# Graph-norm statistics chain moved from the start of the second phase to the end of the first, regrouped, with the W and M loads issued earlier

A Trainium2 kernel in raw Bass, reviewed for correctness before it was run.

## The reference

~~~python
import numpy as np
import jax
import jax.numpy as jnp
def _softmax(x, axis=-1):
    return jax.nn.softmax(x, axis=axis)
def _gelu(x):
    return jax.nn.gelu(x, approximate=True)
def _silu(x):
    return jax.nn.silu(x)
def _sigmoid(x):
    return jax.nn.sigmoid(x)
def _layernorm(x, axis=-1, eps=1e-05):
    m = jnp.mean(x, axis=axis, keepdims=True)
    v = jnp.var(x, axis=axis, keepdims=True)
    return (x - m) / jnp.sqrt(v + eps)
def _scatter_add(tgt, idx, src, axis=0):
    return tgt.at[idx].add(src)
def _segment_sum(src, seg, n):
    return jax.ops.segment_sum(src, seg, n)
kernel_name = 'mk_gnn_preln_d2_gnn_r64_19785d'
def setup_inputs(seed: int=0):
    np.random.seed(seed)
    _w = jnp.asarray
    def _rec_inputs():
        import jax
        import jax.numpy as jnp
        _gk = jax.random.key(seed)
        x = -0.0002117 + 1 * jax.random.normal(jax.random.fold_in(_gk, 1), (50000, 256), jnp.float32)
        src = jax.random.randint(jax.random.fold_in(_gk, 2), (12500,), 0, 50000, jnp.int32)
        dst = jnp.minimum((50000 * jax.random.uniform(jax.random.fold_in(_gk, 3), (12500,)) ** 2.0).astype(jnp.int32), 49999)
        _o = jnp.argsort(dst, stable=True)
        src = src[_o]
        dst = dst[_o]
        edge_attr_256 = -5.16925e-05 + 1.00005 * jax.random.normal(jax.random.fold_in(_gk, 13), (12500, 256), jnp.float32)
        return (x, src, dst, edge_attr_256)
    x, src, dst, edge_attr_256 = _rec_inputs()
    def _L0_gnn_setup():
        import jax, jax.numpy as jnp
        import numpy as np
        N_NODES = 100000
        N_EDGES = 6250
        C = 256
        NUM_GRAPHS = 64
        EPS = 1e-05
        key = jax.random.key(seed)
        ks = jax.random.split(key, 12)
        x = jax.random.normal(ks[0], (N_NODES, C), dtype=jnp.float32)
        edge_index = jax.random.randint(ks[1], (2, N_EDGES), 0, N_NODES, dtype=jnp.int32)
        edge_attr = jax.random.normal(ks[2], (N_EDGES, C), dtype=jnp.float32)
        batch = jnp.sort(jax.random.randint(ks[3], (N_NODES,), 0, NUM_GRAPHS, dtype=jnp.int32))
        s1 = 1.0 / np.sqrt(C)
        s2 = 1.0 / np.sqrt(2 * C)
        W1 = jax.random.normal(ks[4], (C, 2 * C), dtype=jnp.float32) * s1
        b1 = jnp.zeros((2 * C,), dtype=jnp.float32)
        bn_gamma = jnp.ones((2 * C,), dtype=jnp.float32)
        bn_beta = jnp.zeros((2 * C,), dtype=jnp.float32)
        W2 = jax.random.normal(ks[5], (2 * C, C), dtype=jnp.float32) * s2
        b2 = jnp.zeros((C,), dtype=jnp.float32)
        ln_w = jnp.ones((C,), dtype=jnp.float32)
        ln_b = jnp.zeros((C,), dtype=jnp.float32)
        gn_w = jnp.ones((C,), dtype=jnp.float32)
        gn_b = jnp.zeros((C,), dtype=jnp.float32)
        gn_ms = jnp.ones((C,), dtype=jnp.float32)
        return dict(x=x, edge_index=edge_index, edge_attr=edge_attr, batch=batch, W1=W1, b1=b1, bn_gamma=bn_gamma, bn_beta=bn_beta, W2=W2, b2=b2, ln_w=ln_w, ln_b=ln_b, gn_w=gn_w, gn_b=gn_b, gn_ms=gn_ms)
    _L0_gnn_all = _L0_gnn_setup()
    _L0_gnn_in = {k: v for k, v in _L0_gnn_all.items() if k in ('W1', 'b1', 'bn_gamma', 'bn_beta', 'W2', 'b2', 'ln_w', 'ln_b', 'gn_w', 'gn_b', 'gn_ms')}
    del _L0_gnn_all
    def _L1_gnn_setup():
        import jax, jax.numpy as jnp
        import numpy as np
        N_NODES = 10000
        N_EDGES = 5000
        D = 256
        key = jax.random.key(seed)
        k_x, k_w, k_m, k_s, k_d = jax.random.split(key, 5)
        x = jax.random.normal(k_x, (N_NODES, D), dtype=jnp.float32)
        W = jax.random.normal(k_w, (D, D), dtype=jnp.float32)
        M = jax.random.normal(k_m, (D, D), dtype=jnp.float32)
        edge_src = jax.random.randint(k_s, (N_EDGES,), 0, N_NODES, dtype=jnp.int64)
        edge_dst = jax.random.randint(k_d, (N_EDGES,), 0, N_NODES, dtype=jnp.int64)
        return {'x': x, 'W': W, 'M': M, 'edge_src': edge_src, 'edge_dst': edge_dst}
    _L1_gnn_all = _L1_gnn_setup()
    _L1_gnn_in = {k: v for k, v in _L1_gnn_all.items() if k in ('W', 'M')}
    del _L1_gnn_all
    return {'x': x, 'src': src, 'dst': dst, 'edge_attr_256': edge_attr_256, 'L0_gnn_W1': _L0_gnn_in['W1'], 'L0_gnn_b1': _L0_gnn_in['b1'], 'L0_gnn_bn_gamma': _L0_gnn_in['bn_gamma'], 'L0_gnn_bn_beta': _L0_gnn_in['bn_beta'], 'L0_gnn_W2': _L0_gnn_in['W2'], 'L0_gnn_b2': _L0_gnn_in['b2'], 'L0_gnn_ln_w': _L0_gnn_in['ln_w'], 'L0_gnn_ln_b': _L0_gnn_in['ln_b'], 'L0_gnn_gn_w': _L0_gnn_in['gn_w'], 'L0_gnn_gn_b': _L0_gnn_in['gn_b'], 'L0_gnn_gn_ms': _L0_gnn_in['gn_ms'], 'L1_gnn_W': _L1_gnn_in['W'], 'L1_gnn_M': _L1_gnn_in['M']}
def reference(x, src, dst, edge_attr_256, L0_gnn_W1, L0_gnn_b1, L0_gnn_bn_gamma, L0_gnn_bn_beta, L0_gnn_W2, L0_gnn_b2, L0_gnn_ln_w, L0_gnn_ln_b, L0_gnn_gn_w, L0_gnn_gn_b, L0_gnn_gn_ms, L1_gnn_W, L1_gnn_M):
    import jax
    import jax.numpy as jnp
    def _L0_gnn_ref(x, edge_index, edge_attr, batch, W1, b1, bn_gamma, bn_beta, W2, b2, ln_w, ln_b, gn_w, gn_b, gn_ms):
        import jax, jax.numpy as jnp
        import numpy as np
        N_NODES = 100000
        N_EDGES = 6250
        C = 256
        NUM_GRAPHS = 64
        EPS = 1e-05
        src, dst = (edge_index[0], edge_index[1])
        msg = jax.nn.relu(x[src] + edge_attr)
        agg = jnp.zeros_like(x).at[dst].add(msg)
        h = x + agg
        h = h @ W1 + b1
        mu = jnp.mean(h, axis=0)
        var = jnp.mean((h - mu) ** 2, axis=0)
        h = (h - mu) / jnp.sqrt(var + EPS) * bn_gamma + bn_beta
        h = jax.nn.relu(h) @ W2 + b2
        cnt = jax.ops.segment_sum(jnp.ones((h.shape[0],), h.dtype), batch, NUM_GRAPHS)
        denom = jnp.maximum(cnt, 1.0) * C
        mean_g = jax.ops.segment_sum(h.sum(axis=1), batch, NUM_GRAPHS) / denom
        h = h - mean_g[batch][:, None]
        var_g = jax.ops.segment_sum((h * h).sum(axis=1), batch, NUM_GRAPHS) / denom
        h = h * jax.lax.rsqrt(var_g + EPS)[batch][:, None] * ln_w + ln_b
        cnt_c = jnp.maximum(cnt, 1.0)[:, None]
        mean = jax.ops.segment_sum(h, batch, NUM_GRAPHS) / cnt_c
        out = h - mean[batch] * gn_ms
        var2 = jax.ops.segment_sum(out * out, batch, NUM_GRAPHS) / cnt_c
        out = out * jax.lax.rsqrt(var2 + EPS)[batch] * gn_w + gn_b
        out = jax.nn.relu(out)
        return x + out
    def _L1_gnn_ref(x, W, M, edge_src, edge_dst):
        import jax, jax.numpy as jnp
        import numpy as np
        N_NODES = 10000
        N_EDGES = 5000
        D = 256
        self_term = x @ W
        msg = x @ M
        agg = jax.ops.segment_sum(msg[edge_src], edge_dst, num_segments=x.shape[0])
        return jax.nn.relu(self_term + agg)
    edge_index = jnp.stack([src, dst])
    batch0 = jnp.zeros((50000,), jnp.int32)
    h = jnp.maximum(_layernorm(x, axis=-1), 0.0)
    x = x + _L0_gnn_ref(h, edge_index, edge_attr_256, batch0, L0_gnn_W1, L0_gnn_b1, L0_gnn_bn_gamma, L0_gnn_bn_beta, L0_gnn_W2, L0_gnn_b2, L0_gnn_ln_w, L0_gnn_ln_b, L0_gnn_gn_w, L0_gnn_gn_b, L0_gnn_gn_ms)
    h = jnp.maximum(_layernorm(x, axis=-1), 0.0)
    x = x + _L1_gnn_ref(h, L1_gnn_W, L1_gnn_M, src, dst)
    return x
_drawn_inputs = setup_inputs
def setup_inputs(seed=0):
    import zlib
    import numpy as np
    out = dict(_drawn_inputs(seed))
    spreads = {'L0_gnn_b1': (0.0, 2.0),
     'L0_gnn_bn_gamma': (1.0, 0.2),
     'L0_gnn_bn_beta': (0.0, 0.276),
     'L0_gnn_b2': (0.0, 0.573),
     'L0_gnn_ln_w': (1.0, 0.6),
     'L0_gnn_ln_b': (0.0, 0.767),
     'L0_gnn_gn_w': (1.0, 0.2),
     'L0_gnn_gn_b': (0.0, 0.1),
     'L0_gnn_gn_ms': (1.0, 0.2)}
    factors = {}
    for name, (base, spread) in spreads.items():
        noise = np.random.default_rng([zlib.crc32(name.encode()), seed]).standard_normal(out[name].shape)
        drawn = base * np.exp(spread * noise) if base else spread * noise
        out[name] = jnp.asarray(drawn.astype(out[name].dtype))
    for name, factor in factors.items():
        out[name] = (out[name] * factor).astype(out[name].dtype)
    return out
~~~

## The kernel before

This version passed the check below.

Parts that the change does not touch are left out, as marked.

~~~python
import concourse.bass as bass
from concourse import mybir
from contextlib import ExitStack
import math
FP32 = mybir.dt.float32
FP32R = mybir.dt.float32r
I32 = mybir.dt.int32
ALU = mybir.AluOpType
ACT = mybir.ActivationFunctionType
NODES, CH, HID, EDGES = 50000, 256, 512, 12500
P = 128
T = 4
GC = P * T
WHOLE = NODES // GC
NG = WHOLE + 1
LAST = (NODES - WHOLE * GC) // T
COLS = NG * T
UW, RU = 24, 8
KC = CH // P
HC = HID // P
EP = P - 1
ET = -(-EDGES // EP)
EREST = EDGES - EP * (ET - 1)
ST = -(-EDGES // P)
SREST = EDGES - P * (ST - 1)
NO_ROW = 1 << 20
EPS = 1e-5
CA = CH + 16
SQ = 32
QUADS = P // SQ
# ... lines 31 to 39 left out
def inside(at, n):
    return not is_int(at[0]) or 0 <= at[0] < n
def after(eng, sem, count):
    if not is_int(count) or count > 0:
        eng.wait_ge(sem, count)
def group_shape(k):
    return (LAST, T) if is_int(k) and k == NG - 1 else (P, T)
# ... lines 47 to 69 left out
GU, EU = 6, 6
EH = EU // 2
AHEAD = 9
LAST_IDS = 10
# ... lines 74 to 93 left out
def gnn_kernel(nc, x, src, dst, edge_attr, W1, b1, bn_gamma, bn_beta, W2, b2, ln_w, ln_b,
               gn_w, gn_b, gn_ms, W, M, out):
    sum_table = nc.dram_tensor("sum_table", (ET * P, CH), FP32, kind="Internal").ap()
    id_table = nc.dram_tensor("id_table", (P * COLS, 1), I32, kind="Internal").ap()
    dst_table = nc.dram_tensor("dst_table", (ET * P,), I32, kind="Internal").ap()
    sorted_src = nc.dram_tensor("sorted_src", (ST * P, 1), I32, kind="Internal").ap()
    sorted_dst = nc.dram_tensor("sorted_dst", (ST * P, 1), I32, kind="Internal").ap()
    sorted_attr = nc.dram_tensor("sorted_attr", (ST * P, CH), FP32, kind="Internal").ap()
    xy_table = nc.dram_tensor("xy_table", (NG, P, 2, T * CH), FP32, kind="Internal").ap()
    x1_table = nc.dram_tensor("x1_table", (NODES, CH), FP32, kind="Internal").ap()
    x1d_table = nc.dram_tensor("x1d_table", (ET * P, CH), FP32, kind="Internal").ap()
    ht_table = nc.dram_tensor("ht_table", (2, QUADS, SQ, KC, QUADS, P), FP32, kind="Internal").ap()
    with ExitStack() as ctx:
        def sb(name, shape, dt=FP32, scope=ctx, side="left"):
            size = 4 * math.prod(shape[1:])
            return scope.enter_context(nc.sbuf_tensor(name, shape, dt, side=side, align_bytes=512 if size >= 512 else 64))
        weights = ctx.enter_context(ExitStack())
        phase = []
        def sem(name):
            phase.append(nc.alloc_semaphore(name))
# ... lines 114 to 118 left out
        bank = [ctx.enter_context(nc.psum_tensor(f"bank{i}", [P, 512], FP32)) for i in range(2)]
        pair = [ctx.enter_context(nc.psum_tensor(f"pair{i}", [P, 2, 512], FP32)) for i in range(3)]
# ... lines 121 to 130 left out
        WM = sb("WM", [P, 2, KC, CH])
# ... lines 132 to 155 left out
        SC = 8
        CW = ST * P // SC
# ... lines 158 to 222 left out
        G, B = bank[0], (bank[1], pair[2][:, 1, :])
        tot_ps = pair[0][:, 0, 0:CH]
        GH = 3
# ... lines 226 to 271 left out
            e_bc = sb("e_bc", [P, EU, P], I32, scope=scope)
            e_sel = sb("e_sel", [P, EU, P], scope=scope)
            est6 = sb("est6", [P, EU, 2, 6], scope=scope)
            emv = sb("emv", [P, EU, 2, 2], scope=scope)
            esd = sb("esd", [P, EU, 2], scope=scope)
            esr = sb("esr", [P, EU, 2], scope=scope)
            er = sb("er", [P, EU, 2], scope=scope)
            enb = sb("enb", [P, EU, 2], scope=scope)
        def turn_over(pe, target, times):
            for _ in range(times):
                pe.matmul(target, ident[:], W1s[:, 0, :], start=True, stop=True)
        c0 = sem("c0")
        d_copied = sem("d_copied")
        d_made = sem("d_made")
        t_made = sem("t_made")
        wt_made = sem("wt_made")
        q_made = sem("q_made")
        var_made = sem("var_made")
        sdev_made = sem("sdev_made")
        N = float(NODES)
        bn_ready = sem("bn_ready")
        sums_made = sem("sums_made")
        NU = 4
        AU = 2
        KEPT = 2 * NU
        MOST = NG - 7
# ... lines 298 to 333 left out
        HIGH_BY_ACT = (0, 2)
# ... lines 335 to 342 left out
        with ExitStack() as scope, nc.Block() as block:
# ... lines 344 to 350 left out
            WT = r32[:].rearrange("p a b -> p (a b)")[:, 2 * CH:2 * CH + KC * HID].rearrange(
# ... lines 352 to 498 left out
            def _(pool):
# ... lines 500 to 503 left out
                def edge(t):
# ... lines 505 to 507 left out
                    pool.indirect_dma_start(e_s[:, s, :], None, x[:, :],
                                            bass.IndirectOffsetOnAxis(ap=index[:, t, 0:1], axis=0),
                                            bounds_check=NODES - 1, oob_is_err=False).then_inc(sd_in[s], 16)
                    pool.indirect_dma_start(e_d[:, s, :], None, x[:, :],
                                            bass.IndirectOffsetOnAxis(ap=index[:, t, 1:2], axis=0),
                                            bounds_check=NODES - 1, oob_is_err=False).then_inc(sd_in[s], 16)
                    if 2 <= t < ET - LAST_IDS + 2:
                        place_id(t - 2)
# ... lines 516 to 530 left out
                with pool.If(pool.value_load(unsorted[0:1, 0:1], min_val=0, max_val=1) > 0):
# ... lines 532 to 541 left out
                    for c in range(SC):
# ... lines 543 to 545 left out
                        pool.dma_start(chunk_i[:, 0:n], dst[c * CW:c * CW + n].rearrange(
                            "(a n) -> a n", a=1).broadcast_to([P, n])).then_inc(chunk_loaded, 16)
                    pool.wait_ge(places_made, 1)
                    def move(t, n):
# ... lines 550 to 609 left out
            def _(act):
                def group(at):
                    one = back(at, 1)
                    if inside(one, NG):
# ... lines 614 to 618 left out
                        act.activation(sd[0:p, s, 0:n], mv[0:p, s, 0:n, 1], ACT.Sqrt,
                                       bias=eps[0:p, :]).then_inc(sd_done, 1)
                    two = back(at, 2)
                    if inside(two, NG):
# ... lines 623 to 641 left out
                def edge(at):
# ... lines 643 to 655 left out
                    if inside(one, ET):
# ... lines 657 to 660 left out
                        act.activation(esd[:, s, :], emv[:, s, :, 1], ACT.Sqrt,
                                       bias=eps[:]).then_inc(esd_done, 1)
                    two = back(at, 2)
                    if inside(two, ET):
# ... lines 665 to 671 left out
                        act.activation(e_hd[:, s, 0:CH], e_d[:, s, :], ACT.Relu,
                                       bias=enb[:, s, 1:2], scale=er[:, s, 1:2]).then_inc(ehn_done, 1)
                act.wait_ge(pads, 1)
                full = EP * (ET - 1)
# ... lines 676 to 774 left out
                act.activation(sums[:, 1:2], G[:, CH + 1 + P:CH + 2 + P], ACT.Copy,
                               scale=1.0 / N).then_inc(d_copied, 1)
                for k in range(2):
                    for piece in norm(k):
                        piece()
                act.wait_ge(var_made, 1)
                act.activation(small[:, 4, :], small[:, 3, :], ACT.Sqrt, bias=eps[:]).then_inc(sdev_made, 1)
                keep_high(0)
                act.wait_ge(bn_ready, 1)
                first_step()
                for k in range(1, NG + 2):
                    step(k)
            @block.vector
            def _(dve):
                def group(at):
                    if inside(at, NG):
                        k = at[0]
                        s, used = ring(at, GU)
                        p, n = group_shape(k)
                        dve.wait_ge(x_in[s], 16 * (used + 1))
                        for j in range(n):
                            last = dve.bn_stats(st6[0:p, s, j, :], xr[0:p, s, j, :])
                        last.then_inc(st_done, 1)
                    two = back(at, 2)
                    if inside(two, NG):
# ... lines 800 to 802 left out
                        dve.wait_ge(sd_done, k + 1)
                        dve.reciprocal(rstd[0:p, bass.ds(k * T, n)], sd[0:p, s, 0:n]).then_inc(rc_done, 1)
                    one = back(at, 1)
                    if inside(one, NG):
# ... lines 807 to 812 left out
                        for j in range(n):
                            last = dve.bn_aggr(mv[0:p, s, j, :], st6[0:p, s, j, :])
                        last.then_inc(var_done, 1)
                    if inside(two, NG):
# ... lines 817 to 823 left out
                def edge(at):
# ... lines 825 to 831 left out
                    if inside(two, ET):
# ... lines 833 to 835 left out
                        after(dve, ehn_done, t - EU + 1)
                        dve.reciprocal(esr[:, s, :], esd[:, s, :]).then_inc(erc_done, 1)
                    one = back(at, 1)
                    if inside(one, ET):
# ... lines 840 to 843 left out
                        dve.bn_aggr(emv[:, s, 0, :], est6[:, s, 0, :])
                        dve.bn_aggr(emv[:, s, 1, :], est6[:, s, 1, :]).then_inc(evar_done, 1)
                    if inside(two, ET):
                        t = two[0]
# ... lines 848 to 900 left out
                dve.wait_ge(falls_turned, 1)
                dve.reduce_max(any_fall[:], pair[1][0:1, 1, 0:ET], axis=mybir.AxisListType.X).then_inc(falls_made, 1)
                dve.wait_ge(falls_made, 3)
                dve.tensor_copy(unsorted[:], any_fall[:]).then_inc(flag_made, 1)
                dve.wait_ge(flag_made, 1)
                with dve.If(dve.value_load(unsorted[0:1, 0:1], min_val=0, max_val=1) > 0):
# ... lines 907 to 913 left out
                    for c in range(SC):
# ... lines 915 to 917 left out
                        dve.wait_ge(chunk_loaded, 16 * (c + 1))
                        dve.tensor_scalar(keys[:, 0:n], chunk_i[:, 0:n], 16384.0, None, ALU.mult).then_inc(chunk_made, 1)
                        dve.wait_ge(chunk_made, c + 1)
                        with dve.Fori(0, ST) as t:
# ... lines 922 to 949 left out
                dve.memset(prev_last[:, 0:1], -1.0)
                dve.tensor_copy(prev_last[:, 1:ET], pair[1][:, 1, 0:ET - 1]).then_inc(idx_chain, 1)
                dve.wait_ge(idx_chain, 1)
                dve.tensor_copy(index[:, :, 0], src_f[:])
# ... lines 954 to 967 left out
                dve.tensor_copy(index[:, :, 3], edge_id[:])
                dve.tensor_scalar(real_edge[:], dst_f[:], float(NODES), 2.0, ALU.is_lt, ALU.mult).then_inc(idx_chain, 1)
                dve.wait_ge(idx_chain, 6)
                dve.memset(er_factor[:, :, 0], 1.0)
# ... lines 972 to 1034 left out
                def stats(k, c):
# ... lines 1036 to 1041 left out
                    if c == KC - 1:
                        one.then_inc(yst_done, 1)
                def most(k):
                    if k in (MOST + 3, MOST + 5):
                        c = (k - MOST - 3) // 2
                        dve.wait_ge(yst_done, MOST)
                        dve.bn_aggr(y_parts[:, c, 0, :], yst[:, c, 0:MOST, :].rearrange("p a b -> p (a b)"))
                def high(k, m):
# ... lines 1050 to 1055 left out
                def low(k, m):
# ... lines 1057 to 1064 left out
                    dve.tensor_tensor(rL[:, k % 2, m, 0:n], r32[:, m, 0:n], rH[:, k % 2, m, 0:n].bitcast(FP32),
                                      ALU.subtract).then_inc(rl_kept, 1)
                def first_step():
                    keep_low(0)
# ... lines 1069 to 1083 left out
                def step(k):
# ... lines 1085 to 1096 left out
                    most(k)
                count = [0]
                def link(ins):
                    count[0] += 1
                    ins.then_inc(c0, 1)
                    dve.wait_ge(c0, count[0])
                dve.wait_ge(d_copied, 1)
                for o, g, f in ((0, 0, 1.0), (P, P, 2.0), (3 * P, CH + 1, 1.0)):
# ... lines 1105 to 1111 left out
                for j in range(KC):
                    last = dve.tensor_tensor(WT[:, j, :], W1s[:, j, :], pair[0][:, j, :], ALU.mult)
                last.then_inc(wt_made, 1)
                add(0)
                dve.wait_ge(q_made, 1)
                link(dve.tensor_copy(small[:, 0:2, :], pair[1][:, 0, 0:8].rearrange("p (a b) -> p a b", a=2)))
                zq, zm = small[:, 0, :], small[:, 1, :]
                link(dve.tensor_tensor(small[:, 2, :], zm, zm, ALU.mult))
                link(dve.tensor_tensor(small[:, 2, :], zq, small[:, 2, :], ALU.subtract))
                dve.tensor_scalar(small[:, 3, :], small[:, 2, :], 0.0, None, ALU.max).then_inc(var_made, 1)
                link(dve.tensor_tensor(small[:, 5, :], zm, b1v, ALU.add))
                link(dve.tensor_tensor(small[:, 5, :], b1v, small[:, 5, :], ALU.subtract))
                dve.wait_ge(sdev_made, 1)
                link(dve.reciprocal(small[:, 6, :], small[:, 4, :]))
                link(dve.tensor_tensor(bnA[:], small[:, 6, :], gammav, ALU.mult))
                link(dve.tensor_tensor(small[:, 7, :], bnA[:], small[:, 5, :], ALU.mult))
                dve.tensor_tensor(bnC[:], small[:, 7, :], betav, ALU.add).then_inc(bn_ready, 1)
                first_step()
                for k in range(1, NG + 2):
                    step(k)
            @block.tensor
            def _(pe):
                pe.wait_ge(consts, 1)
                pe.matmul(G[:, :], zeros[:, 0:P], zeros[:, 0:512], start=True, stop=False, skip_group_check=True)
                for b in B:
                    pe.matmul(b[:, :], zeros[:, 0:P], zeros[:, 0:512], start=True, stop=False, skip_group_check=True)
                pe.wait_ge(ones_made, 1)
                def add(o, a, b):
                    return pe.matmul(o, a, b, start=False, stop=False, skip_group_check=True)
                def group(at):
                    at = back(at, 3)
                    if not inside(at, NG):
                        return
# ... lines 1145 to 1170 left out
                pe.wait_ge(falls_made, 2)
                pe.transpose(pair[1][0:1, 1, 0:ET], falls[:, P:P + 1], ident[0:ET, 0:ET]).then_inc(falls_turned, 1)
                pe.wait_ge(falls_made, 3)
                pe.wait_ge(rows_float, 1)
# ... lines 1175 to 1181 left out
                pe.wait_ge(vec_loaded, 16 * 9)
                pe.transpose(pair[2][:, 0, 0:24], vec_rows[:], ident[0:24, 0:24]).then_inc(vec_turned, 1)
                pe.matmul(G[:, 0:4], zeros[:, 0:P], zeros[:, 0:4], start=False, stop=True, skip_group_check=True)
                for b in B:
# ... lines 1186 to 1235 left out
                for o in range(KC):
                    for l in range(KC):
                        last = pe.matmul(pair[0][:, o, :], Dm[:, l * CH + o * P:l * CH + o * P + P],
                                         W1s[:, l, :], start=l == 0, stop=l == KC - 1)
                last.then_inc(t_made, 1)
                for m in range(HC):
                    for l in range(KC):
                        pe.matmul(pair[1][:, 0, 4 + m:5 + m], W1s[:, l, m * P:m * P + P], mh[:, l:l + 1],
                                  start=l == 0, stop=l == KC - 1)
                pe.wait_ge(wt_made, 1)
                for m in range(HC):
                    for l in range(KC):
                        last = pe.matmul(pair[1][:, 0, m:m + 1], WT[:, l, m * P:m * P + P], ones[:],
                                         start=l == 0, stop=l == KC - 1)
                last.then_inc(q_made, 1)
                turn(0)
                pe.wait_ge(var_made, 1)
                for k in range(NG + 1):
                    step(k)
        weights.close()
        next_phase()
        c1 = sem("c1")
        mu_in = sem("mu_in")
        mu_made = sem("mu_made")
        vg_in = sem("vg_in")
        vg_made = sem("vg_made")
        v1_made = sem("v1_made")
        s1_made = sem("s1_made")
        v2_made = sem("v2_made")
        s2_made = sem("s2_made")
        gn_ready = sem("gn_ready")
        mu, vg = pair[0][:, 0, 0:1], pair[0][:, 1, 0:1]
        row = [small[:, i, 0:2] for i in range(16)]
        RL = 12
        OL = 4
        TURNED = (NG - 4, NG - 2)
        LEAD = 10
        ALL = NG
        def skipped(s):
            return 1 if s < KEPT else 0
        w_loaded = sem("w_loaded")
        xy_in = [sem(f"xy_in{s}") for s in range(RL)]
        x1_out = [sem(f"x1_out{s}") for s in range(RU)]
        o_out = [sem(f"o_out{s}") for s in range(OL)]
        xd_out = [sem(f"xd_out{s}") for s in range(RU)]
# ... lines 1281 to 1294 left out
        XS = 56
        XU = 28
        LATE = 36
        XH = 7
        FOUR = 4
# ... lines 1300 to 1325 left out
        with ExitStack() as scope, nc.Block() as block:
# ... lines 1327 to 1372 left out
            def _(sp):
# ... lines 1374 to 1395 left out
                        sp.wait_ge(x1_done, k + 1)
                        sp.dma_start(group_rows(x1_table, k), x1r[0:p, s, 0:n, :]).then_inc(x1_out[s], 16)
                    ahead = back(at, -LEAD)
                    if not is_int(ahead[0]) or ahead[0] >= RL:
                        load(ahead)
                    late = back(at, 8)
                    if inside(late, NG):
                        k = late[0]
                        s, _ = ring(late, OL)
                        p, n = group_shape(k)
                        sp.wait_ge(o_done, k + 1)
                        sp.dma_start(group_rows(out, k), orr[0:p, s, 0:n, :]).then_inc(o_out[s], 16)
                for k in range(KEPT, RL):
                    load((k, k, 0, UW))
                sp.dma_start(Ws, W.rearrange("(k p) n -> p k n", p=P)).then_inc(w_loaded, 16)
                sp.dma_start(Ms, M.rearrange("(k p) n -> p k n", p=P)).then_inc(w_loaded, 16)
                def edge_step(at):
                    t = at[0]
                    s, _ = ring(at, XH)
                    after(sp, sel4_done, t - XH + 1)
                    sp.nop(nofuse=True)
                    sp.dma_start(e_bc[:, s, :], dst_columns(t)).then_inc(bc4_in[s], 16)
                    load_targets(back(at, -2))
                def load_targets(at):
                    if not inside(at, ET):
                        return
                    t = at[0]
                    s, _ = ring(at, XU)
# ... lines 1424 to 1442 left out
            def _(pool):
# ... lines 1444 to 1476 left out
                def gather(t):
# ... lines 1478 to 1480 left out
                    pool.indirect_dma_start(source_rows(t), None, x1_table[:, :],
                                            bass.IndirectOffsetOnAxis(ap=index[:, t, 0:1], axis=0),
                                            bounds_check=NODES - 1, oob_is_err=False).then_inc(s4_in[s // FOUR], 16)
                def scatter(t):
                    s = t % XU
# ... lines 1486 to 1501 left out
            def _(act):
                def step(at):
                    if inside(at, NG):
# ... lines 1505 to 1511 left out
                        for c in range(KC):
                            last = act.activation(gr[:, f, c, 0:m], y[:, c, 0:m], ACT.Relu,
                                                  bias=gnQ[:, c:c + 1], scale=gnP[:, c:c + 1])
                        last.then_inc(g_done, 1)
                    three = back(at, 3)
                    if inside(three, NG):
# ... lines 1518 to 1521 left out
                        after(act, rc3_done, k - RU + 1)
                        act.activation(sd[0:p, s, 0:n], mv[0:p, s, 0:n, 1], ACT.Sqrt,
                                       bias=eps[0:p, :]).then_inc(sd3_done, 1)
                    six = back(at, 6)
                    if inside(six, NG):
# ... lines 1527 to 1531 left out
                        for c in range(KC):
                            last = act.activation(h1T[:, s, c, 0:n], pair[1][:, c, 0:n], ACT.Copy)
                        last.then_inc(h1t_kept, 1)
                    four = back(at, 4)
                    if inside(four, NG):
                        k = four[0]
                        s, _ = ring(four, RU)
                        f, _ = ring(four, 2)
                        p, n = group_shape(k)
                        act.wait_ge(nb3_done, k + 1)
                        after(act, h1t_made, k - 1)
                        for j in range(n):
                            last = act.activation(h1r[0:p, f, j, :], x1r[0:p, s, j, :], ACT.Relu,
                                                  bias=n3[0:p, s, j:j + 1], scale=r3[0:p, s, j:j + 1])
                        last.then_inc(h1_done, 1)
                act.wait_ge(v1_made, 1)
                act.activation(row[4], row[3], ACT.Sqrt, bias=eps[:]).then_inc(s1_made, 1)
                act.wait_ge(v2_made, 1)
                act.activation(row[10], row[9], ACT.Sqrt, bias=eps[:]).then_inc(s2_made, 1)
                act.wait_ge(gn_ready, 1)
                def edge_step(at):
                    one = back(at, 1)
                    if inside(one, ET):
                        t = one[0]
                        s, _ = ring(one, XU)
                        act.wait_ge(var4_done, t + 1)
                        after(act, rc4_done, t - XU + 1)
                        act.activation(esd[:, s, :], emv[:, s, :, 1], ACT.Sqrt, bias=eps[:]).then_inc(sd4_done, 1)
                    four = back(at, 4)
                    if inside(four, ET):
                        t = four[0]
                        s, _ = ring(four, XH)
# ... lines 1564 to 1568 left out
                    if inside(two, ET):
# ... lines 1570 to 1575 left out
                        act.activation(e_hs[:, h, :], source_rows(t), ACT.Relu,
                                       bias=enb[:, s, 0:1], scale=er[:, s, 0:1])
                        act.activation(e_hd[:, h, :], e_d[:, s, :], ACT.Relu,
                                       bias=enb[:, s, 1:2], scale=er[:, s, 1:2]).then_inc(hn4_done, 1)
                for k in range(NG + 5):
                    step((k, k % UW, k // UW, UW))
# ... lines 1582 to 1589 left out
            def _(dve):
                def step(at):
                    one = back(at, 1)
                    if inside(one, NG):
# ... lines 1594 to 1604 left out
                        dve.tensor_tensor(flat(x1r[:, b, :, :], p, n), flat(xh, p, n),
                                          flat(pair[0][:, :, :], p, n), ALU.add).then_inc(x1_done, 1)
                    four = back(at, 4)
                    if inside(four, NG):
# ... lines 1609 to 1612 left out
                        after(dve, h1_done, k - RU + 1)
                        dve.reciprocal(r3[0:p, s, 0:n], sd[0:p, s, 0:n]).then_inc(rc3_done, 1)
                    two = back(at, 2)
                    if inside(two, NG):
# ... lines 1617 to 1632 left out
                    if inside(three, NG):
# ... lines 1634 to 1639 left out
                        for j in range(n):
                            last = dve.bn_aggr(mv[0:p, s, j, :], st6[0:p, s, j, :])
                        last.then_inc(var3_done, 1)
                    seven = back(at, 7)
                    if inside(seven, NG):
                        k = seven[0]
                        s, used = ring(seven, OL)
                        b, _ = ring(seven, RU)
                        p, n = group_shape(k)
                        dve.wait_ge(u_made, k + 1)
                        after(dve, o_out[s], 16 * used)
                        dve.scalar_tensor_tensor(out=flat(orr[:, s, :, :], p, n), in0=flat(u_pair(k)[:, :, :], p, n),
                                                 scalar=0.0, in1=flat(x1r[:, b, :, :], p, n),
                                                 op0=ALU.max, op1=ALU.add).then_inc(o_done, 1)
                count = [0]
                def link(ins):
                    count[0] += 1
                    ins.then_inc(c1, 1)
                    dve.wait_ge(c1, count[0])
                for c in range(KC):
                    last = dve.bn_aggr(y_parts[:, c, 1, :], yst[:, c, MOST:NG, :].rearrange("p a b -> p (a b)"))
                E, V = ymv[:, :, 0], ymv[:, :, 1]
                early = MOST * GC / NODES
                link(last)
                link(dve.tensor_tensor(row[13], y_parts[:, :, 0, 0], y_parts[:, :, 1, 0], ALU.subtract))
                dve.scalar_tensor_tensor(out=E, in0=row[13], scalar=early, in1=y_parts[:, :, 1, 0],
                                         op0=ALU.mult, op1=ALU.add).then_inc(mu_in, 1)
                dve.scalar_tensor_tensor(out=row[13], in0=row[13], scalar=early * (1 - early), in1=row[13],
                                         op0=ALU.mult, op1=ALU.mult)
                link(dve.tensor_scalar(row[14], y_parts[:, :, 0, 1], early, None, ALU.mult))
                link(dve.scalar_tensor_tensor(out=row[14], in0=y_parts[:, :, 1, 1], scalar=1 - early, in1=row[14],
                                              op0=ALU.mult, op1=ALU.add))
                link(dve.tensor_tensor(V, row[14], row[13], ALU.add))
                dve.wait_ge(mu_in, 1)
                dve.wait_ge(mu_made, 1)
                link(dve.tensor_copy(row[15], mu.broadcast_to([P, 2])))
                link(dve.tensor_tensor(row[0], E, row[15], ALU.subtract))
                link(dve.tensor_tensor(row[1], row[0], row[0], ALU.mult))
                dve.tensor_tensor(row[2], row[1], V, ALU.add).then_inc(vg_in, 1)
                dve.wait_ge(vg_made, 1)
                dve.tensor_copy(row[3], vg.broadcast_to([P, 2])).then_inc(v1_made, 1)
                dve.wait_ge(s1_made, 1)
                link(dve.reciprocal(row[5], row[4]))
                link(dve.tensor_tensor(row[5], row[5], lnwv, ALU.mult))
                link(dve.tensor_tensor(row[6], row[0], row[5], ALU.mult))
                link(dve.tensor_tensor(row[6], row[6], lnbv, ALU.add))
                link(dve.tensor_tensor(row[7], row[6], gnmsv, ALU.mult))
                link(dve.tensor_tensor(row[8], row[6], row[7], ALU.subtract))
                link(dve.tensor_tensor(row[8], row[8], row[8], ALU.mult))
                link(dve.tensor_tensor(row[9], row[5], row[5], ALU.mult))
                link(dve.tensor_tensor(row[9], row[9], V, ALU.mult))
                dve.tensor_tensor(row[9], row[9], row[8], ALU.add).then_inc(v2_made, 1)
                link(dve.tensor_tensor(row[11], row[15], row[5], ALU.mult))
                link(dve.tensor_tensor(row[11], lnbv, row[11], ALU.subtract))
                link(dve.tensor_tensor(row[11], row[11], row[7], ALU.subtract))
                dve.wait_ge(s2_made, 1)
                link(dve.reciprocal(row[12], row[10]))
                link(dve.tensor_tensor(row[12], row[12], gnwv, ALU.mult))
                link(dve.tensor_tensor(gnP[:], row[5], row[12], ALU.mult))
                link(dve.tensor_tensor(row[11], row[11], row[12], ALU.mult))
                dve.tensor_tensor(gnQ[:], row[11], gnbv, ALU.add).then_inc(gn_ready, 1)
                def edge_step(at):
                    if inside(at, ET):
                        t = at[0]
                        s, used = ring(at, XU)
                        dve.wait_ge(d4_in[s // FOUR], 16 * (FOUR * used + in_quartet(t, ET)))
                        dve.wait_ge(s4_in[t % XS // FOUR], 16 * (FOUR * (t // XS) + in_quartet(t, ET)))
                        dve.bn_stats(est6[:, s, 0, :], source_rows(t))
                        dve.bn_stats(est6[:, s, 1, :], e_d[:, s, :]).then_inc(st4_done, 1)
                    two = back(at, 2)
                    if inside(two, ET):
                        t = two[0]
                        s, _ = ring(two, XU)
                        dve.wait_ge(sd4_done, t + 1)
                        after(dve, hn4_done, t - XU + 1)
                        dve.reciprocal(er[:, s, :], esd[:, s, :]).then_inc(rc4_done, 1)
                    one = back(at, 1)
                    if inside(one, ET):
# ... lines 1718 to 1721 left out
                        dve.nop(nofuse=True)
                        dve.bn_aggr(emv[:, s, 0, :], est6[:, s, 0, :])
                        dve.bn_aggr(emv[:, s, 1, :], est6[:, s, 1, :]).then_inc(var4_done, 1)
                    if inside(two, ET):
                        t = two[0]
# ... lines 1727 to 1734 left out
                        after(dve, sum4_kept, t - XH + 1)
                        dve.tensor_scalar(e_sel[:, h, :], e_bc[:, h, :], own_key[:, bass.ds(t, 1)], None, ALU.is_equal)
                        dve.tensor_scalar(e_go[:, h, :], e_bc[:, h, :], prev_last[:, bass.ds(t, 1)], None,
                                          ALU.is_equal).then_inc(sel4_done, 1)
# ... lines 1739 to 1773 left out
            def _(pe):
                def step(at):
                    if inside(at, NG):
# ... lines 1777 to 1781 left out
                        for j in range(n):
                            for c in range(KC):
                                last = pe.transpose(tile_of(pair[0], j)[0:p, c * P:(c + 1) * P],
                                                    gr[:, s, c, j * p:j * p + p], ident[:])
                        last.then_inc(gt_made, 1)
# ... lines 1787 to 1789 left out
                    if inside(five, NG):
# ... lines 1791 to 1795 left out
                        for c in range(KC):
                            for j in range(n):
                                last = pe.transpose(pair[1][:, c, j * p:j * p + p],
                                                    h1r[0:p, s, j, c * P:(c + 1) * P], ident[0:p, 0:p])
                        last.then_inc(h1t_made, 1)
                    six = back(at, 6)
                    if inside(six, NG):
# ... lines 1803 to 1805 left out
                        if is_int(k) and k == 0:
                            pe.wait_ge(w_loaded, 32)
                        pe.wait_ge(h1t_kept, k + 1)
                        if k == NG - 4 and k in TURNED:
                            pe.wait_ge(x1_done, NG)
                        elif k > NG - 4 and TURNED:
                            pe.wait_ge(o_done, k - 1)
                        else:
                            after(pe, o_done, k)
                        for j in range(n):
                            for c in range(KC):
                                last = pe.matmul(tile_of(u_pair(k), j)[0:p, :], h1T[:, s, c, j * p:j * p + p],
                                                 Ws[:, c, :], start=c == 0, stop=c == KC - 1)
                        last.then_inc(u_made, 1)
                pe.wait_ge(mu_in, 1)
                for c in range(KC):
                    last = pe.matmul(mu, mean_of[:], ymv[:, c, 0:1], start=c == 0, stop=c == KC - 1)
                last.then_inc(mu_made, 1)
                pe.wait_ge(vg_in, 1)
                for c in range(KC):
                    last = pe.matmul(vg, mean_of[:], row[2][:, c:c + 1], start=c == 0, stop=c == KC - 1)
                last.then_inc(vg_made, 1)
                pe.wait_ge(v1_made, 1)
                turn_over(pe, bank[0][:, :], 4)
                def edge_step(at):
                    three = back(at, 3)
                    if inside(three, ET):
                        t = three[0]
                        s, _ = ring(three, XH)
                        pe.wait_ge(hn4_done, t + 1)
                        pe.wait_ge(sel4_done, t + 1)
                        after(pe, sum4_kept, t - 1)
                        for c in range(KC):
                            last = pe.matmul(sT_ps[ring(three, 2)[0]][:, c * P:(c + 1) * P], e_hs[:, s, c * P:(c + 1) * P],
                                             e_sel[:, s, :], start=True, stop=True)
# ... lines 1841 to 1849 left out
                    if inside(five, ET):
# ... lines 1851 to 1855 left out
                        if t < 2:
                            pe.wait_ge(o_done, NG - 1)
                        parts = [(e_hT[:, s, c, :], Ws[:, c, :]) for c in range(KC)]
                        parts += [(e_sT(s, c), Ms[:, c, :]) for c in range(KC)]
                        for i, (a, w) in enumerate(parts):
                            last = pe.matmul(u_ps[ring(five, 2)[0]], a, w,
# ... lines 1862 to 1867 left out
_INS = ['x', 'src', 'dst', 'edge_attr_256', 'L0_gnn_W1', 'L0_gnn_b1', 'L0_gnn_bn_gamma', 'L0_gnn_bn_beta',
        'L0_gnn_W2', 'L0_gnn_b2', 'L0_gnn_ln_w', 'L0_gnn_ln_b', 'L0_gnn_gn_w', 'L0_gnn_gn_b', 'L0_gnn_gn_ms',
        'L1_gnn_W', 'L1_gnn_M']
def kernel(**inputs):
# ... lines 1872 to 1877 left out
    for name in _INS:
        a = _np.ascontiguousarray(inputs[name])
        arrays[f"in_{name}"] = a
        args.append(nc.dram_tensor(f"in_{name}", a.shape, _mybir.dt.from_np(a.dtype), kind="ExternalInput").ap())
    out = nc.dram_tensor("out", (NODES, CH), _mybir.dt.float32, kind="ExternalOutput").ap()
# ... lines 1883 to 1886 left out
~~~

## The change

The chain that turns the per-channel statistics of y into the scale gnP and offset gnQ now runs at the tail of the first block, right after the last bn_stats, so the second phase can start its groups at once. Terms that need neither the mean nor the variance (1 - gn_ms, ln_w squared, ln_w squared times V) are computed while TensorE or ScalarE is busy, and fewer operations wait on their predecessor. In the second phase SP issues the loads of W and M ahead of the prefetched xy groups.

~~~diff
--- before.py
+++ after.py
@@ -280,8 +280,19 @@
         def turn_over(pe, target, times):
             for _ in range(times):
                 pe.matmul(target, ident[:], W1s[:, 0, :], start=True, stop=True)
         c0 = sem("c0")
+        c1 = sem("c1")
+        mu_in = sem("mu_in")
+        mu_made = sem("mu_made")
+        vg_in = sem("vg_in")
+        vg_made = sem("vg_made")
+        v1_made = sem("v1_made")
+        s1_made = sem("s1_made")
+        v2_made = sem("v2_made")
+        s2_made = sem("s2_made")
+        mu, vg = pair[0][:, 0, 0:1], pair[0][:, 1, 0:1]
+        gn = [small[:, i, 0:2] for i in range(16)]
         d_copied = sem("d_copied")
         d_made = sem("d_made")
         t_made = sem("t_made")
         wt_made = sem("wt_made")
@@ -783,8 +794,12 @@
                 act.wait_ge(bn_ready, 1)
                 first_step()
                 for k in range(1, NG + 2):
                     step(k)
+                act.wait_ge(v1_made, 1)
+                act.activation(gn[4], gn[3], ACT.Sqrt, bias=eps[:]).then_inc(s1_made, 1)
+                act.wait_ge(v2_made, 1)
+                act.activation(gn[10], gn[9], ACT.Sqrt, bias=eps[:]).then_inc(s2_made, 1)
             @block.vector
             def _(dve):
                 def group(at):
                     if inside(at, NG):
@@ -1128,8 +1143,61 @@
                 dve.tensor_tensor(bnC[:], small[:, 7, :], betav, ALU.add).then_inc(bn_ready, 1)
                 first_step()
                 for k in range(1, NG + 2):
                     step(k)
+                count2 = [0]
+                def link2(ins):
+                    count2[0] += 1
+                    ins.then_inc(c1, 1)
+                    dve.wait_ge(c1, count2[0])
+                dve.wait_ge(yst_done, NG)
+                for c in range(KC):
+                    last = dve.bn_aggr(y_parts[:, c, 1, :], yst[:, c, MOST:NG, :].rearrange("p a b -> p (a b)"))
+                E, V = ymv[:, :, 0], ymv[:, :, 1]
+                early = MOST * GC / NODES
+                link2(last)
+                link2(dve.tensor_tensor(gn[13], y_parts[:, :, 0, 0], y_parts[:, :, 1, 0], ALU.subtract))
+                dve.scalar_tensor_tensor(out=E, in0=gn[13], scalar=early, in1=y_parts[:, :, 1, 0],
+                                         op0=ALU.mult, op1=ALU.add).then_inc(mu_in, 1)
+                dve.scalar_tensor_tensor(out=gn[12], in0=gn[13], scalar=early * (1 - early), in1=gn[13],
+                                         op0=ALU.mult, op1=ALU.mult)
+                dve.tensor_scalar(gn[7], gnmsv, -1.0, 1.0, ALU.mult, ALU.add)
+                dve.tensor_tensor(gn[9], lnwv, lnwv, ALU.mult)
+                link2(dve.tensor_scalar(gn[14], y_parts[:, :, 0, 1], early, None, ALU.mult))
+                link2(dve.scalar_tensor_tensor(out=gn[14], in0=y_parts[:, :, 1, 1], scalar=1 - early, in1=gn[14],
+                                               op0=ALU.mult, op1=ALU.add))
+                link2(dve.tensor_tensor(V, gn[14], gn[12], ALU.add))
+                dve.tensor_tensor(gn[9], gn[9], V, ALU.mult)
+                dve.wait_ge(mu_in, 1)
+                dve.wait_ge(mu_made, 1)
+                dve.tensor_copy(gn[15], mu.broadcast_to([P, 2]))
+                link2(dve.tensor_tensor(gn[0], E, mu.broadcast_to([P, 2]), ALU.subtract))
+                link2(dve.tensor_tensor(gn[1], gn[0], gn[0], ALU.mult))
+                dve.tensor_tensor(gn[2], gn[1], V, ALU.add).then_inc(vg_in, 1)
+                link2(dve.tensor_tensor(gn[6], gn[0], lnwv, ALU.mult))
+                dve.wait_ge(vg_made, 1)
+                dve.tensor_copy(gn[3], vg.broadcast_to([P, 2])).then_inc(v1_made, 1)
+                dve.wait_ge(s1_made, 1)
+                link2(dve.reciprocal(gn[4], gn[4]))
+                dve.tensor_tensor(gn[5], gn[4], lnwv, ALU.mult)
+                dve.scalar_tensor_tensor(out=gn[9], in0=gn[9], scalar=gn[4][:, 0:1], in1=gn[4],
+                                         op0=ALU.mult, op1=ALU.mult)
+                link2(dve.scalar_tensor_tensor(out=gn[6], in0=gn[6], scalar=gn[4][:, 0:1], in1=lnbv,
+                                               op0=ALU.mult, op1=ALU.add))
+                link2(dve.tensor_tensor(gn[8], gn[6], gn[7], ALU.mult))
+                link2(dve.tensor_tensor(gn[1], gn[8], gn[8], ALU.mult))
+                dve.tensor_tensor(gn[9], gn[9], gn[1], ALU.add).then_inc(v2_made, 1)
+                dve.tensor_tensor(gn[12], gn[6], gnmsv, ALU.mult)
+                link2(dve.tensor_tensor(gn[11], gn[15], gn[5], ALU.mult))
+                link2(dve.tensor_tensor(gn[11], lnbv, gn[11], ALU.subtract))
+                link2(dve.tensor_tensor(gn[11], gn[11], gn[12], ALU.subtract))
+                dve.tensor_tensor(gn[11], gn[11], gnwv, ALU.mult)
+                link2(dve.tensor_tensor(gn[5], gn[5], gnwv, ALU.mult))
+                dve.wait_ge(s2_made, 1)
+                link2(dve.reciprocal(gn[10], gn[10]))
+                dve.tensor_tensor(gnP[:], gn[5], gn[10], ALU.mult)
+                link2(dve.tensor_tensor(gn[11], gn[11], gn[10], ALU.mult))
+                dve.tensor_tensor(gnQ[:], gn[11], gnbv, ALU.add)
             @block.tensor
             def _(pe):
                 pe.wait_ge(consts, 1)
                 pe.matmul(G[:, :], zeros[:, 0:P], zeros[:, 0:512], start=True, stop=False, skip_group_check=True)
@@ -1251,22 +1319,18 @@
                 turn(0)
                 pe.wait_ge(var_made, 1)
                 for k in range(NG + 1):
                     step(k)
+                pe.wait_ge(mu_in, 1)
+                for c in range(KC):
+                    last = pe.matmul(mu, mean_of[:], ymv[:, c, 0:1], start=c == 0, stop=c == KC - 1)
+                last.then_inc(mu_made, 1)
+                pe.wait_ge(vg_in, 1)
+                for c in range(KC):
+                    last = pe.matmul(vg, mean_of[:], gn[2][:, c:c + 1], start=c == 0, stop=c == KC - 1)
+                last.then_inc(vg_made, 1)
         weights.close()
         next_phase()
-        c1 = sem("c1")
-        mu_in = sem("mu_in")
-        mu_made = sem("mu_made")
-        vg_in = sem("vg_in")
-        vg_made = sem("vg_made")
-        v1_made = sem("v1_made")
-        s1_made = sem("s1_made")
-        v2_made = sem("v2_made")
-        s2_made = sem("s2_made")
-        gn_ready = sem("gn_ready")
-        mu, vg = pair[0][:, 0, 0:1], pair[0][:, 1, 0:1]
-        row = [small[:, i, 0:2] for i in range(16)]
         RL = 12
         OL = 4
         TURNED = (NG - 4, NG - 2)
         LEAD = 10
@@ -1404,12 +1468,12 @@
                         s, _ = ring(late, OL)
                         p, n = group_shape(k)
                         sp.wait_ge(o_done, k + 1)
                         sp.dma_start(group_rows(out, k), orr[0:p, s, 0:n, :]).then_inc(o_out[s], 16)
+                sp.dma_start(Ws, W.rearrange("(k p) n -> p k n", p=P)).then_inc(w_loaded, 16)
+                sp.dma_start(Ms, M.rearrange("(k p) n -> p k n", p=P)).then_inc(w_loaded, 16)
                 for k in range(KEPT, RL):
                     load((k, k, 0, UW))
-                sp.dma_start(Ws, W.rearrange("(k p) n -> p k n", p=P)).then_inc(w_loaded, 16)
-                sp.dma_start(Ms, M.rearrange("(k p) n -> p k n", p=P)).then_inc(w_loaded, 16)
                 def edge_step(at):
                     t = at[0]
                     s, _ = ring(at, XH)
                     after(sp, sel4_done, t - XH + 1)
@@ -1543,13 +1607,8 @@
                         for j in range(n):
                             last = act.activation(h1r[0:p, f, j, :], x1r[0:p, s, j, :], ACT.Relu,
                                                   bias=n3[0:p, s, j:j + 1], scale=r3[0:p, s, j:j + 1])
                         last.then_inc(h1_done, 1)
-                act.wait_ge(v1_made, 1)
-                act.activation(row[4], row[3], ACT.Sqrt, bias=eps[:]).then_inc(s1_made, 1)
-                act.wait_ge(v2_made, 1)
-                act.activation(row[10], row[9], ACT.Sqrt, bias=eps[:]).then_inc(s2_made, 1)
-                act.wait_ge(gn_ready, 1)
                 def edge_step(at):
                     one = back(at, 1)
                     if inside(one, ET):
                         t = one[0]
@@ -1650,55 +1709,8 @@
                         after(dve, o_out[s], 16 * used)
                         dve.scalar_tensor_tensor(out=flat(orr[:, s, :, :], p, n), in0=flat(u_pair(k)[:, :, :], p, n),
                                                  scalar=0.0, in1=flat(x1r[:, b, :, :], p, n),
                                                  op0=ALU.max, op1=ALU.add).then_inc(o_done, 1)
-                count = [0]
-                def link(ins):
-                    count[0] += 1
-                    ins.then_inc(c1, 1)
-                    dve.wait_ge(c1, count[0])
-                for c in range(KC):
-                    last = dve.bn_aggr(y_parts[:, c, 1, :], yst[:, c, MOST:NG, :].rearrange("p a b -> p (a b)"))
-                E, V = ymv[:, :, 0], ymv[:, :, 1]
-                early = MOST * GC / NODES
-                link(last)
-                link(dve.tensor_tensor(row[13], y_parts[:, :, 0, 0], y_parts[:, :, 1, 0], ALU.subtract))
-                dve.scalar_tensor_tensor(out=E, in0=row[13], scalar=early, in1=y_parts[:, :, 1, 0],
-                                         op0=ALU.mult, op1=ALU.add).then_inc(mu_in, 1)
-                dve.scalar_tensor_tensor(out=row[13], in0=row[13], scalar=early * (1 - early), in1=row[13],
-                                         op0=ALU.mult, op1=ALU.mult)
-                link(dve.tensor_scalar(row[14], y_parts[:, :, 0, 1], early, None, ALU.mult))
-                link(dve.scalar_tensor_tensor(out=row[14], in0=y_parts[:, :, 1, 1], scalar=1 - early, in1=row[14],
-                                              op0=ALU.mult, op1=ALU.add))
-                link(dve.tensor_tensor(V, row[14], row[13], ALU.add))
-                dve.wait_ge(mu_in, 1)
-                dve.wait_ge(mu_made, 1)
-                link(dve.tensor_copy(row[15], mu.broadcast_to([P, 2])))
-                link(dve.tensor_tensor(row[0], E, row[15], ALU.subtract))
-                link(dve.tensor_tensor(row[1], row[0], row[0], ALU.mult))
-                dve.tensor_tensor(row[2], row[1], V, ALU.add).then_inc(vg_in, 1)
-                dve.wait_ge(vg_made, 1)
-                dve.tensor_copy(row[3], vg.broadcast_to([P, 2])).then_inc(v1_made, 1)
-                dve.wait_ge(s1_made, 1)
-                link(dve.reciprocal(row[5], row[4]))
-                link(dve.tensor_tensor(row[5], row[5], lnwv, ALU.mult))
-                link(dve.tensor_tensor(row[6], row[0], row[5], ALU.mult))
-                link(dve.tensor_tensor(row[6], row[6], lnbv, ALU.add))
-                link(dve.tensor_tensor(row[7], row[6], gnmsv, ALU.mult))
-                link(dve.tensor_tensor(row[8], row[6], row[7], ALU.subtract))
-                link(dve.tensor_tensor(row[8], row[8], row[8], ALU.mult))
-                link(dve.tensor_tensor(row[9], row[5], row[5], ALU.mult))
-                link(dve.tensor_tensor(row[9], row[9], V, ALU.mult))
-                dve.tensor_tensor(row[9], row[9], row[8], ALU.add).then_inc(v2_made, 1)
-                link(dve.tensor_tensor(row[11], row[15], row[5], ALU.mult))
-                link(dve.tensor_tensor(row[11], lnbv, row[11], ALU.subtract))
-                link(dve.tensor_tensor(row[11], row[11], row[7], ALU.subtract))
-                dve.wait_ge(s2_made, 1)
-                link(dve.reciprocal(row[12], row[10]))
-                link(dve.tensor_tensor(row[12], row[12], gnwv, ALU.mult))
-                link(dve.tensor_tensor(gnP[:], row[5], row[12], ALU.mult))
-                link(dve.tensor_tensor(row[11], row[11], row[12], ALU.mult))
-                dve.tensor_tensor(gnQ[:], row[11], gnbv, ALU.add).then_inc(gn_ready, 1)
                 def edge_step(at):
                     if inside(at, ET):
                         t = at[0]
                         s, used = ring(at, XU)
@@ -1816,17 +1828,8 @@
                             for c in range(KC):
                                 last = pe.matmul(tile_of(u_pair(k), j)[0:p, :], h1T[:, s, c, j * p:j * p + p],
                                                  Ws[:, c, :], start=c == 0, stop=c == KC - 1)
                         last.then_inc(u_made, 1)
-                pe.wait_ge(mu_in, 1)
-                for c in range(KC):
-                    last = pe.matmul(mu, mean_of[:], ymv[:, c, 0:1], start=c == 0, stop=c == KC - 1)
-                last.then_inc(mu_made, 1)
-                pe.wait_ge(vg_in, 1)
-                for c in range(KC):
-                    last = pe.matmul(vg, mean_of[:], row[2][:, c:c + 1], start=c == 0, stop=c == KC - 1)
-                last.then_inc(vg_made, 1)
-                pe.wait_ge(v1_made, 1)
                 turn_over(pe, bank[0][:, :], 4)
                 def edge_step(at):
                     three = back(at, 3)
                     if inside(three, ET):
~~~

## The check

The check is the build for the chip, then a run in the instruction-level simulator with its race detector on. The run must end, and the outputs must be finite and agree with the reference within bounds. The ways it can end:

A. it passes
B. a data race: two accesses to the same memory (SBUF, PSUM or DRAM) that nothing orders, a PSUM bank conflict among them
C. a semaphore race: a wait that different increments can meet, or an increment or clear that is not ordered with a wait and can change what the wait sees
D. deadlock or hang: instructions wait on each other for ever, whether the build finds the cycle, the simulator stops, or the run times out
E. NaN or inf turns up in an output or on the way
F. wrong values: finite, but they differ from the reference by more than the check allows
G. a read of memory that was never written or still holds another tile's data, or an access out of bounds
H. the build refuses the kernel: no space, an operand or instruction that the hardware rules do not allow, or a check of the builder such as low-precision accumulation
I. the chip stops the program with an error

## The review, before the run

**VectorE chain.** The VectorE page of the Trainium skill says that program order alone does not make a same-engine read-after-write safe. Every unlinked result must therefore be followed by a completed wait on a later VectorE operation before it is read, unless a wait on its own increment, an explicit drain or the block boundary orders the two.
- `gn[12]`, `gn[7]` and the first `gn[9]` are covered by the `link2` on `gn[14]`.
- `gn[9] * V` and `gn[15]` are covered by the `link2` on `gn[0]`.
- `gn[5]` and the third `gn[9]` are covered by the `link2` on the updated `gn[6]`.
- The reused `gn[12]` is covered by the first `link2` on `gn[11]`.
- `gn[11] * gnwv` is covered by the `link2` on `gn[5]`.
- `E` has its own `dve.wait_ge(mu_in, 1)`.

No uncovered read was found.

**Cross-engine order.**
- `gn[2]` reaches PE through `vg_in`, and `vg` returns through `vg_made`.
- `gn[3]` and `gn[4]` go through `v1_made` and `s1_made`; `gn[9]` and `gn[10]` go through `v2_made` and `s2_made`.
- The in-place reciprocals of `gn[4]` and `gn[10]` follow those waits.
- Each of these semaphores gets exactly one increment, and `c1` is incremented and awaited only by VectorE. There is no cycle: each engine reaches the tail after its own step loop.

**Reuse of `small`.** The batch-norm chain used rows 0 to 7. ScalarE read row 3 and wrote row 4 before `sdev_made`, which VectorE awaited. VectorE read row 4 before `bn_ready`, which ScalarE awaited. In the code shown, the chain leaves its results in separate tensors `bnA` and `bnC`.

**`yst_done`.** It is incremented once per group, at `c == KC - 1`, which gives NG = 98 in all. `dve.wait_ge(yst_done, NG)` is reachable because the stats all sit in earlier steps of the same engine. `most` fills `y_parts[:, c, 0, :]` at k = 94 and 96, before the tail.

**PSUM, the place of least trust.** `mu` and `vg` lie in `pair[0]`, and a block boundary no longer separates them from the step loop.
- The code of `step` is not shown, so the contents of `pair[0]` in the last trips must be inferred.
- If it holds the transposed input or the hidden product, its readers finished before PE could issue the last y matmul, so PE itself is ordered.
- If it holds y, `mu_in` orders only what precedes the last stats. That includes the ScalarE evacuation if bn_stats reads the SBUF copy. It does not if VectorE reads PSUM separately.
- y must carry b2, so evacuation before the stats is the likely form. `turn(0)` after the wait on `wt_made` also fits `pair[0]` as the transpose target.
- `mu` and `vg` use different banks, and both groups open with `start=c == 0`.

**Phase boundary.** `gnQ` now has no increment and `gn_ready` is gone, so ScalarE relies on the end of the block. The passing version relied on the same boundary: its second block read `yst` with no wait after the first block's bn_stats.

**Second phase.**
- Without the `v1_made` wait, `turn_over(pe, bank[0][:, :], 4)` starts earlier. That wait ordered it only after the chain, which wrote neither `W1s` nor `bank[0]`. PE still runs it before its steps.
- The two weight DMAs still total 32 for `pe.wait_ge(w_loaded, 32)`, and their destination is unchanged.

**Algebra.**
- `gn[8]` = g6·(1 − gn_ms) equals the old row6 − row7.
- The variance term is ln_w²·V·r², with one factor r taken from column 0. Both columns hold the same broadcast `vg`, so r² is right.
- `gn[11]` is (ln_b − mu·r·ln_w − g6·gn_ms)·gn_w divided by the second deviation, as before.
- Rounding differs only in the last bits.

**Build.** No SBUF tensor is added. Nine semaphores move into the first phase and one is dropped. Each VectorE operation takes at most one PSUM input. `ymv`, `gnP`, `gnQ` and `mean_of` must already exist in the first phase; they appear to be outer tensors beside `y_parts`, which the first phase already writes.

Chances: A 80%, B 10%, C 1%, D 2%, E 1%, F 2%, G 1%, H 3%, I 0%.

Forecast: A

## The result

The version passed the check. It also gave the right result on a Trainium2 chip.

## An earlier try

An earlier version of this change failed with a data race:

~~~text
RaceCondition: Single-core race (core 0)
READ(yst) without proper synchronization with prior op WRITE(yst) which is DVE instruction #3404, but this READ is only synchronized with DVE instructions through #3403.
Prior Instruction I-14207 : DVE BNStats wait:S[y_kept]>=97 out=[dt.float32@yst_set+576:[[1176, 128], [1, 6]]] in=[dt.float32@yr_set:[[2048, 128], [1, 512]]] 
Current Instruction I-14212 : DVE BNStatsAggregate out=[dt.float32@y_parts_set+2:[[8, 128], [1, 2]]] in=[dt.float32@yst_set+546:[[1176, 128], [1, 42]]] 
~~~

From that version to this one:

~~~diff
--- before.py
+++ after.py
@@ -1143,18 +1143,19 @@
                 dve.tensor_tensor(bnC[:], small[:, 7, :], betav, ALU.add).then_inc(bn_ready, 1)
                 first_step()
                 for k in range(1, NG + 2):
                     step(k)
                 count2 = [0]
                 def link2(ins):
                     count2[0] += 1
                     ins.then_inc(c1, 1)
                     dve.wait_ge(c1, count2[0])
+                dve.wait_ge(yst_done, NG)
                 for c in range(KC):
                     last = dve.bn_aggr(y_parts[:, c, 1, :], yst[:, c, MOST:NG, :].rearrange("p a b -> p (a b)"))
                 E, V = ymv[:, :, 0], ymv[:, :, 1]
                 early = MOST * GC / NODES
                 link2(last)
                 link2(dve.tensor_tensor(gn[13], y_parts[:, :, 0, 0], y_parts[:, :, 1, 0], ALU.subtract))
                 dve.scalar_tensor_tensor(out=E, in0=gn[13], scalar=early, in1=y_parts[:, :, 1, 0],
                                          op0=ALU.mult, op1=ALU.add).then_inc(mu_in, 1)
                 dve.scalar_tensor_tensor(out=gn[12], in0=gn[13], scalar=early * (1 - early), in1=gn[13],
~~~

## Which parts matter

Each of these was run through the same check:

- the change without its part at lines 1132 to 1268 (from `@block.tensor`) of the kernel before: was refused by the build ("AssertionError: semaphore name "c1" already allocated /   line 1837, in kernel: gnn_kernel(nc, *args, out) /   line 1272, in gnn_kernel: c1 = sem("c1")")

## Why

**The `yst` read, shown by the earlier try.** The two versions differ by one line, `dve.wait_ge(yst_done, NG)`. Without it the race detector reported a `READ(yst)` that nothing ordered after DVE instruction #3404.

The addresses show which groups are involved. NODES // 512 is 97, so NG = 98 and MOST = NG - 7 = 91. The aggregate reads from element 546 = 91 · 6, for 42 = 7 · 6 elements: groups 91 to 97 of c = 0. The reported write starts at 576 = 96 · 6, so it holds the statistics of group 96. Its wait, `S[y_kept]>=97`, is k + 1 for that group.

Writer and reader are both on VectorE. The Trainium skill's VectorE page states that program order on that engine does not make such a read safe. In the kernel before, the same read stood in the second block and had no wait of its own, and that version passed; the block boundary lay between writer and reader. Moving the chain took the boundary away, and the wait replaces it. `yst_done` rises once per group, at `if c == KC - 1:`, so only the value 98 covers groups 96 and 97.

**The regrouped chain.** Fewer results are linked, so each unlinked one that VectorE itself reads again here needs a completed wait, on its own increment or on that of a later VectorE operation, before that read. There are 18 `link2` calls, and each waits for its own count on `c1`, which no other engine touches.
- The early terms `gn[12]`, `gn[7]` and `gn[9]` lie before link 3, on the first `gn[14]`.
- `gn[9] * V` and `gn[15]` lie before link 6, on `gn[0]`.
- `gn[5]` and the scaled `gn[9]` lie before link 10, on the second `gn[6]`.
- The second `gn[12]` lies before link 13, and the product `gn[11] * gnwv` before link 16.

Moving a read of one of these above its covering link would recreate the kind of race reported for `yst`. Not run.

**Exchanges between engines.** `mu_in`, `mu_made`, `vg_in`, `vg_made`, `v1_made`, `s1_made`, `v2_made` and `s2_made` each get one increment and are awaited at 1. VectorE finishes its reads of `mu` before `vg_in` lets PE write `vg`, and the two lie in different banks of `pair[0]`.

**`pair[0]` after the step loop.** The failing write is a BNStats whose input is `yr_set`, and it waits on `y_kept`. By these names the statistics read a kept copy of y and wait until it has been made. `mu_in` follows all the statistics, so it also follows those copies. The bodies of the first block's `step` are almost wholly left out, so which data last used `pair[0]` stays open; the pass shows that no conflict was found.

**`gnP` and `gnQ`.** The last writes carry no increment, and `gn_ready` is gone. Their ScalarE readers are in the second block, behind the same boundary that ordered `yst` in the kernel before.

**Numerics.** `gn[6] * (1 - gn_ms)` replaces `row[6]` minus `row[6]` times gn_ms, and ln_w² · V · r² replaces (r · ln_w)² · V. The scalar `gn[4][:, 0:1]` may serve both columns because `vg.broadcast_to([P, 2])` makes them equal.

**The part left out.** Without the edits around the tensor block, the build refused a second `c1 = sem("c1")`. That shows the parts belong together and says nothing about ordering. No run separates the earlier W and M loads from the rest.

## On a chip

This version also gave the right result on a Trainium2 chip, which speaks for the inputs and the timing of that run. The PSUM page of the Trainium skill says that two engines in one bank and quadrant at once raise an error and can spoil data; the chip result shows no wrong output. Nothing shown says whether the moved chain and earlier loads save time.

## The review in hindsight

The forecast was right. A sound step was the rule stated at the start: "Every unlinked result must therefore be followed by a completed wait on a later VectorE operation before it is read", with a wait on its own increment, an explicit drain or the block boundary as the other ways. It was applied to each unlinked `gn` result that VectorE itself reads again, with the covering link named.

There is one real weakness. For `yst_done` the review checked the count of increments and whether the wait is reachable: "`dve.wait_ge(yst_done, NG)` is reachable because the stats all sit in earlier steps of the same engine." It did not say that the line is needed, although it noted under the phase boundary that "its second block read `yst` with no wait after the first block's bn_stats". Putting those two sentences together gives the earlier failure: the move removes the boundary, and only this wait stands in for it.

The place named as least trusted was `pair[0]` in PSUM. The guess "evacuation before the stats is the likely form" agrees with the tool message, where BNStats reads `yr_set` after a wait on `y_kept`. The first block's `step` was left out almost whole, so leaving a chance for a race there was fair.

## What to carry to other kernels

When code moves across a block boundary, list every buffer it reads or overwrites that the code before the boundary also used, and find what now orders those accesses in place of the boundary. The need stands even when writer and reader are both on VectorE: here one missing wait on VectorE's own statistics was a data race. Make the awaited count cover the last writer; here that is all 98 groups. When links are thinned out of a VectorE chain, name for each unlinked result the later wait that covers it before its reader.
